# A change to a kernel

A Trainium2 kernel in Tile for eight cores. Each change is traced through the code before it is run; then its result is given, and at the end why.

## The inputs

From the reference program:

~~~python
kernel_name = 'mk_macaron_d1_jaxref_r8_862635'
~~~

The reference program's inputs, by name, type and shape, before any split over the cores:

~~~text
L0_attn_x: bfloat16 [4, 512, 128]
L0_attn_Wq: bfloat16 [128, 128]
L0_attn_Wk: bfloat16 [128, 128]
L0_attn_Wv: bfloat16 [128, 128]
L0_attn_Wo: bfloat16 [128, 128]
L0_ffn_Wqkv: bfloat16 [6, 128, 3072]
L0_ffn_q_scale: bfloat16 [6, 64]
L0_ffn_k_scale: bfloat16 [6, 64]
L0_ffn_Wo: bfloat16 [6, 1024, 128]
L0_ffn_ln_g: bfloat16 [6, 128]
L0_ffn_ln_b: bfloat16 [6, 128]
L0_ffn_W1: bfloat16 [6, 128, 682]
L0_ffn_b1: bfloat16 [6, 682]
L0_ffn_W2: bfloat16 [6, 341, 128]
L0_ffn_b2: bfloat16 [6, 128]
~~~

## The kernel

This version passes the check below.

~~~python
import numpy as np
import ml_dtypes
from concourse import bass, mybir
AF = mybir.ActivationFunctionType
OP = mybir.AluOpType
F32 = mybir.dt.float32
BF = mybir.dt.bfloat16
ACT = mybir.EngineType.Activation
RG = [list(range(8))]
DEPTH, HEADS, DH, INNER, DI = 6, 16, 64, 1024, 341
NT, HALO = 128, 32
NK = NT + HALO
DINC = [128, 128, 85]
def input_shard_spec():
    return {"L0_attn_x": ("core_a", ("core_b", "hbm"), None)}
def _tables():
    half = np.arange(0, 64, 2, dtype=np.float64)
    inv_freq = 1.0 / 10000.0 ** (half / 64)
    base = (half + 0.4 * 64) / (1.4 * 64)
    pos = np.arange(-HALO, NT, dtype=np.float64)
    ang = pos[None, :] * inv_freq[:, None]
    sc = base[:, None] ** ((pos[None, :] - 48.0) / 16.0)
    cos, sin = np.cos(ang), np.sin(ang)
    def rows(lo, hi):
        return np.concatenate([lo, hi, lo, hi], 0)
    qc = rows(cos * sc, cos * sc)
    qs = rows(-sin * sc, sin * sc)
    kc = rows(cos / sc, cos / sc)
    ks = rows(-sin / sc, sin / sc)
    return np.stack([qc, qs, kc, ks], 1)
def _bf(a):
    return np.ascontiguousarray(a).astype(ml_dtypes.bfloat16)
def _masks():
    kap = np.arange(64)
    q = np.arange(32)
    bad = ~((q[:, None] <= kap[None, :]) & (kap[None, :] <= q[:, None] + 32))
    m = np.zeros((2, 64, 128), np.float32)
    for s in range(2):
        for eo in range(2):
            for r in range(2):
                b = bad.copy()
                if s == 0 and eo == 0 and r == 0:
                    b = b | (kap[None, :] < 32)
                m[s, eo * 32:eo * 32 + 32, r * 64:r * 64 + 64] = np.where(b, -10000.0, 0.0)
    full = np.stack([m[0 if c % 4 == 0 else 1] for c in range(8)])
    return np.concatenate([full, full], 1)
def kernel(tc, ins, outs):
    nc = tc.nc
    V, S, G, T = nc.vector, nc.scalar, nc.gpsimd, nc.tensor
    pid_sp = nc.sync.partition_id()
    pid_v = nc.vector.partition_id()
    pid_g = nc.gpsimd.partition_id()
    with tc.tile_pool(name="cst", bufs=1) as cst, tc.tile_pool(name="wts", bufs=1) as wts, \
            tc.tile_pool(name="st", bufs=1) as st, tc.tile_pool(name="wk", bufs=2) as wk, \
            tc.psum_pool(name="ps", bufs=4) as ps, tc.psum_pool(name="ps2", bufs=1) as ps2:
        def pbank(b=0):
            return ps.tile([128, 512], F32, name="pb")
        S.preload_act_table_set("natural_log_exp_and_others")
        xin = cst.tile([128, 2, 128], BF, name="xin")
        nc.sync.dma_start(out=xin[:], in_=ins["L0_attn_x"].rearrange("b s h -> s b h"))
        eye = cst.tile([128, 128], BF, name="eye")
        nc.sync.dma_start(out=eye[:], in_=nc.inline_tensor(_bf(np.eye(128)), "c_eye")[:])
        cen = cst.tile([128, 128], BF, name="cen")
        nc.sync.dma_start(out=cen[:], in_=nc.inline_tensor(_bf(np.eye(128) - 1.0 / 128), "c_cen")[:])
        onesd = cst.tile([128, 128], BF, name="onesd")
        V.memset(onesd[:], 1.0 / 128)
        ones = cst.tile([128, 64], BF, name="ones")
        V.memset(ones[:], 1.0)
        flag = cst.tile([128, 1], F32, name="flag")
        fl = np.ones((8, 128, 1), np.float32)
        fl[0] = fl[4] = 0
        nc.sync.dma_start(out=flag[:], in_=nc.inline_tensor(fl, "c_flag")[bass.ds(pid_sp, 1)].rearrange("a p f -> (a p) f"))
        maskA = cst.tile([128, 128], BF, name="maskA")
        nc.sync.dma_start(out=maskA[:], in_=nc.inline_tensor(_bf(_masks()), "c_mask")[bass.ds(pid_sp, 1)].rearrange("a p f -> (a p) f"))
        eye2 = cst.tile([128, 64], BF, name="eye2")
        nc.sync.dma_start(out=eye2[:], in_=nc.inline_tensor(_bf(np.concatenate([np.eye(64)] * 2)), "c_eye2")[:])
        tab0 = cst.tile([128, 4, NK], BF, name="tab0")
        nc.sync.dma_start(out=tab0[:], in_=nc.inline_tensor(_bf(_tables()), "c_tab")[:])
        sel = np.zeros((128, 4, 8), np.float32)
        selT = np.zeros((128, 4, 128), np.float32)
        for hp in range(4):
            for e in range(2):
                sel[e * 64:e * 64 + 64, hp, 2 * hp + e] = 1
                selT[2 * hp + e, hp, e * 64:e * 64 + 64] = 1
        selt = cst.tile([128, 4, 8], BF, name="selt")
        nc.sync.dma_start(out=selt[:], in_=nc.inline_tensor(_bf(sel), "c_sel")[:])
        selTt = cst.tile([128, 4, 128], BF, name="selTt")
        nc.sync.dma_start(out=selTt[:], in_=nc.inline_tensor(_bf(selT), "c_selT")[:])
        indn = np.zeros((128, 2, 384), np.float32)
        for r in range(12):
            g, c = (r % 6) // 3, r % 3
            indn[r, g, 128 * c:128 * c + 128] = 1
        ind = cst.tile([128, 2, 384], BF, name="ind")
        nc.sync.dma_start(out=ind[:], in_=nc.inline_tensor(_bf(indn), "c_ind")[:])
        b_ln = cst.tile([128, 1], F32, name="b_ln")
        V.memset(b_ln[:], 1e-5)
        b_nrm = cst.tile([128, 1], F32, name="b_nrm")
        V.memset(b_nrm[:], 1e-24)
        b_att = cst.tile([128, 1], F32, name="b_att")
        V.memset(b_att[:], 1e-6)
        rowsd = {}
        for nm, n in (("L0_ffn_q_scale", 64), ("L0_ffn_k_scale", 64), ("L0_ffn_ln_g", 128),
                      ("L0_ffn_ln_b", 128), ("L0_ffn_b1", 2 * DI), ("L0_ffn_b2", 128)):
            t = cst.tile([DEPTH, n], BF, name="r" + nm)
            nc.scalar.dma_start(out=t[:], in_=ins[nm][:, :])
            rowsd[nm] = t
        srow = cst.tile([DEPTH, 4, 128], BF, name="srow")
        for i, nm in enumerate(("L0_ffn_q_scale", "L0_ffn_k_scale")):
            src = rowsd[nm]
            for e in range(2):
                V.tensor_copy(srow[:, 2 * i, 64 * e:64 * e + 64], src[:])
                V.tensor_copy(srow[:, 2 * i + 1, 64 * e:64 * e + 32], src[:, 32:64])
                V.tensor_copy(srow[:, 2 * i + 1, 64 * e + 32:64 * e + 64], src[:, 0:32])
        scol = cst.tile([128, 4, DEPTH], F32, name="scol")
        gcol = cst.tile([128, DEPTH], F32, name="gcol")
        bcol = cst.tile([128, DEPTH], BF, name="bcol")
        b2col = cst.tile([128, DEPTH], F32, name="b2col")
        b1col = cst.tile([128, 6, DEPTH], F32, name="b1col")
        V.memset(b1col[:], 0.0)
        pv = pbank()
        for i in range(4):
            T.matmul(pv[:, 6 * i:6 * i + 6], srow[:, i, :], eye[0:6, 0:6], start=True, stop=True)
        T.matmul(pv[:, 24:30], rowsd["L0_ffn_ln_g"][:], eye[0:6, 0:6], start=True, stop=True)
        T.matmul(pv[:, 30:36], rowsd["L0_ffn_ln_b"][:], eye[0:6, 0:6], start=True, stop=True)
        T.matmul(pv[:, 36:42], rowsd["L0_ffn_b2"][:], eye[0:6, 0:6], start=True, stop=True)
        for g in range(2):
            for c in range(3):
                o = g * DI + c * 128
                n = DINC[c]
                T.matmul(pv[0:n, 42 + 6 * (3 * g + c):48 + 6 * (3 * g + c)], rowsd["L0_ffn_b1"][:, o:o + n], eye[0:6, 0:6], start=True, stop=True)
        V.tensor_copy(scol[:], pv[:, 0:24].rearrange("p (a l) -> p a l", a=4))
        V.tensor_copy(gcol[:], pv[:, 24:30])
        V.tensor_copy(bcol[:], pv[:, 30:36])
        V.tensor_copy(b2col[:], pv[:, 36:42])
        for g in range(2):
            for c in range(3):
                n = DINC[c]
                V.tensor_copy(b1col[0:n, 3 * g + c, :], pv[0:n, 42 + 6 * (3 * g + c):48 + 6 * (3 * g + c)])
        W = {}
        def load_layer(l):
            wq = wts.tile([128, 3 * INNER], BF, name=f"wqkv{l}")
            nc.sync.dma_start(out=wq[:], in_=ins["L0_ffn_Wqkv"][l])
            wo = wts.tile([128, 8, 128], BF, name=f"wo{l}")
            nc.sync.dma_start(out=wo[:], in_=ins["L0_ffn_Wo"][l].rearrange("(a p) c -> p a c", p=128))
            w1r = wk.tile([128, 2 * DI], BF, name="w1r", bufs=1)
            nc.sync.dma_start(out=w1r[:], in_=ins["L0_ffn_W1"][l])
            w2 = wts.tile([128, 3, 128], BF, name=f"w2{l}")
            G.memset(w2[:, 2, :], 0.0)
            for c in range(3):
                nc.sync.dma_start(out=w2[0:DINC[c], c, :], in_=ins["L0_ffn_W2"][l, c * 128:c * 128 + DINC[c], :])
            W[l] = dict(wq=wq, wo=wo, w1r=w1r, w2=w2)
        def prep_layer(l):
            d = W[l]
            wq, w1r = d["wq"], d["w1r"]
            wp = wts.tile([128, 2 * INNER], BF, name=f"wp{l}")
            i4 = wq[:, 0:2 * INNER].rearrange("p (h a f) -> p h a f", a=2, f=32)
            o4 = wp[:].rearrange("p (h a f) -> p h a f", a=2, f=32)
            G.tensor_copy(o4[:, :, 0, :], i4[:, :, 1, :])
            G.tensor_copy(o4[:, :, 1, :], i4[:, :, 0, :])
            tab = wts.tile([128, 4, NK], BF, name=f"tbl{l}")
            for i in range(4):
                V.tensor_scalar(tab[:, i, :], tab0[:, i, :], scol[:, i, l:l + 1], None, OP.mult)
            w1 = wts.tile([128, 6, 128], BF, name=f"w1{l}")
            G.memset(w1[:, 2, :], 0.0)
            G.memset(w1[:, 5, :], 0.0)
            b1 = wts.tile([128, 6], F32, name=f"b1{l}")
            pb = pbank()
            for g in range(2):
                for c in range(3):
                    n, o = DINC[c], g * DI + c * 128
                    V.tensor_scalar(w1[:, 3 * g + c, 0:n], w1r[:, o:o + n], gcol[:, l:l + 1], None, OP.mult)
                    T.matmul(pb[0:n, 3 * g + c:3 * g + c + 1], w1r[:, o:o + n], bcol[:, l:l + 1], start=True, stop=True)
            V.tensor_copy(b1[:], b1col[:, :, l])
            for g in range(2):
                for c in range(3):
                    n = DINC[c]
                    V.tensor_tensor(b1[0:n, 3 * g + c:3 * g + c + 1], pb[0:n, 3 * g + c:3 * g + c + 1], b1[0:n, 3 * g + c:3 * g + c + 1], OP.add)
            b1h = wts.tile([128, 12], BF, name=f"b1h{l}")
            V.tensor_copy(b1h[:, 0:6], b1[:])
            V.tensor_tensor(b1h[:, 6:12], b1[:], b1h[:, 0:6], OP.subtract)
            pt = pbank()
            T.matmul(pt[0:12, 0:128], b1h[:], eye[:], start=True, stop=True)
            b1r = wts.tile([128, 128], BF, name=f"b1r{l}")
            G.memset(b1r[:], 0.0)
            V.tensor_copy(b1r[0:12, :], pt[0:12, 0:128])
            d.update(wp=wp, tab=tab, w1=w1, b1r=b1r)
        xT = {}
        for b in range(2):
            pt = pbank()
            T.matmul(pt[:, 0:128], xin[:, b, :], eye[:], start=True, stop=True)
            t = st.tile([128, 128], F32, name=f"xT{b}")
            V.tensor_copy(t[:], pt[:, 0:128])
            xT[b] = t
        def layernorm(b, xb, out_ap):
            pc = pbank(b)
            T.matmul(pc[:, 0:128], cen[:], xb, start=True, stop=True)
            sq = wk.tile([128, 128], BF, name="lnsq")
            S.activation(sq[:], pc[:, 0:128], AF.Square)
            pvv = pbank(b)
            T.matmul(pvv[:, 0:128], onesd[:], sq[:], start=True, stop=True)
            lv = wk.tile([128, 128], F32, name="lnv")
            S.activation(lv[:], pvv[:, 0:128], AF.Ln, bias=b_ln[:])
            rs = wk.tile([128, 128], F32, name="lnr")
            S.activation(rs[:], lv[:], AF.Exp, scale=-0.5)
            V.tensor_tensor(out_ap, pc[:, 0:128], rs[:], OP.mult)
        state = {}
        rrs = []
        for b in range(2):
            rrs.append([])
            for hf in range(2):
                t = st.tile([128, NT + NK], BF, name=f"rr{b}{hf}")
                V.memset(t[:], 0.0)
                rrs[b].append(t)
        xs_bufs, xs_turn = {}, {}
        for tag, n0 in (("xs", HALO), ("xf", 0)):
            for b in range(2):
                xs_bufs[tag, b] = []
                for i in range(2):
                    t = st.tile([128, n0 + NT + 1], BF, name=f"{tag}{b}{i}")
                    V.memset(t[:], 0.0)
                    xs_bufs[tag, b].append(t)
        def put_xs(b, x, n0, tag, mid):
            i = xs_turn[tag, b] = xs_turn.get((tag, b), 1) ^ 1
            xs = xs_bufs[tag, b][i]
            with tc.high_priority():
                G.tensor_copy(xs[0:64, n0:n0 + NT], x[0:64, :])
                G.tensor_copy(xs[64:128, n0 + 1:n0 + 1 + NT], x[64:128, :])
            return xs
        def exchange(b, xs, n0, width):
            msg = wk.tile([128, 8, width], BF, name=f"msg{width}{b}")
            lo = n0 + NT + 1 - width
            src = xs[:, lo:lo + width]
            with tc.collective(replica_groups=RG, shared_outs=[msg[:]], sems=1) as cc:
                (recv,) = cc.sems
                inc = cc.remote_dma_broadcast_einops(msg[:], src, remote_sem=recv, repeat="R p f -> S p R f")
                cc.wait_inc(recv, inc, acquire=[msg[:]])
            slot = bass.ds((pid_g + 7) % 8, 1)
            with tc.high_priority():
                if width > 1:
                    G.tensor_scalar(xs[:, 0:width - 1], msg[:, slot, 0:width - 1].rearrange("p a f -> p (a f)"), flag[:], None, OP.mult)
                G.tensor_scalar(xs[64:128, n0:n0 + 1], msg[64:128, slot, width - 1:width].rearrange("p a f -> p (a f)"), flag[64:128, :], None, OP.mult)
        def inter(gens, lag):
            t = [lag * i for i in range(len(gens))]
            live = list(range(len(gens)))
            now = 0.0
            while live:
                i = min(live, key=lambda k: t[k])
                if t[i] > now:
                    yield t[i] - now
                    now = t[i]
                try:
                    t[i] += next(gens[i])
                except StopIteration:
                    live.remove(i)
            if max(t) > now:
                yield max(t) - now
        def proj(w, off, hps, rhs, n, bank, c0):
            for i, hp in enumerate(hps):
                T.matmul(bank[:, c0 + n * i:c0 + n * i + n], w[:, off + 128 * hp:off + 128 * hp + 128], rhs, start=True, stop=True)
        def attn_half(hf, d, b, xs, qT, kT, vv, oT, hk, hsq):
            wq, wp, tab = d["wq"], d["wp"], d["tab"]
            own = xs[:, HALO:NK]
            hps = range(4 * hf, 4 * hf + 4)
            sq = wk.tile([128, 4, 2 * NT], BF, name=f"sq_{b}", bufs=1)
            def tb(i):
                return tab[:, i, HALO:NK].unsqueeze(1).to_broadcast([128, 4, NT])
            prods = []
            for s in range(2):
                pa, pb = pbank(b), pbank(b)
                proj(wq, s * INNER, hps, own, NT, pa, 0)
                proj(wp, s * INNER, hps, own, NT, pb, 0)
                qr = wk.tile([128, 4, NT], BF, name=f"qr{s}_{b}", bufs=1)
                S.copy(qr[:], pa[:].rearrange("p (a n) -> p a n", a=4))
                V.tensor_tensor(sq[:, :, s * NT:s * NT + NT], qr[:], qr[:], OP.mult)
                c = wk.tile([128, 4, NT], BF, name=f"rc{s}_{b}")
                sn = wk.tile([128, 4, NT], BF, name=f"rs{s}_{b}", bufs=1)
                V.tensor_tensor(sn[:], pb[:].rearrange("p (a n) -> p a n", a=4), tb(2 * s + 1), OP.mult)
                V.tensor_tensor(c[:], qr[:], tb(2 * s), OP.mult)
                V.tensor_tensor(c[:], c[:], sn[:], OP.add)
                prods.append(c)
                yield 2.5
            pn = pbank(b)
            for i in range(4):
                T.matmul(pn[0:8, 0:2 * NT], selt[:, i, :], sq[:, i, :], start=(i == 0), stop=(i == 3))
            for i in range(4):
                T.matmul(pn[0:8, 2 * NT:NT + NK], selt[:, i, :], hsq[:, 4 * hf + i, :], start=(i == 0), stop=(i == 3))
            lnn = wk.tile([8, NT + NK], F32, name=f"lnn_{b}", bufs=1)
            S.activation(lnn[:], pn[0:8, 0:NT + NK], AF.Ln, bias=b_nrm[0:8, :])
            rr = rrs[b][hf]
            S.activation(rr[0:8, :], lnn[:], AF.Exp, scale=-0.5)
            yield 2.0
            for (c0, n, src, dst) in ((0, NT, prods[0][:], qT[:, 4 * hf:4 * hf + 4, :]),
                                      (NT, NT, prods[1][:], kT[:, 4 * hf:4 * hf + 4, HALO:NK]),
                                      (2 * NT, HALO, hk[:, 4 * hf:4 * hf + 4, :], kT[:, 4 * hf:4 * hf + 4, 0:HALO])):
                pr = pbank(b)
                for i in range(4):
                    T.matmul(pr[:, n * i:n * i + n], selTt[:, i, :], rr[:, c0:c0 + n], start=True, stop=True)
                V.tensor_tensor(dst, src, pr[:, 0:4 * n].rearrange("p (a n) -> p a n", a=4), OP.mult)
            yield 2.0
            for eo in range(2):
                pvb = pbank(b)
                T.matmul(pvb[:], xs[:, 32 * eo:32 * eo + 128], wq[:, 2 * INNER + 512 * hf:2 * INNER + 512 * hf + 512], start=True, stop=True)
                S.copy(vv[:, eo, 512 * hf:512 * hf + 512], pvb[:])
            yield 2.0
            pS = ps2.tile([128, 2, 512], F32, name=f"pO{b}")
            for e in range(2):
                T.matmul(pS[:, e, 0:256].rearrange("p (a n) -> p a n", a=4), maskA[64 * e:64 * e + 64, :],
                         eye2[64 * e:64 * e + 64, :].unsqueeze(1).to_broadcast([64, 4, 64]), start=True, stop=True, tile_position=(64 * e, 0))
            for i, hp in enumerate(hps):
                for w in range(4):
                    r, eo = w // 2, w % 2
                    for e in range(2):
                        T.matmul(pS[64 * r:64 * r + 64, e, 64 * i + 32 * eo:64 * i + 32 * eo + 32],
                                 kT[64 * e:64 * e + 64, hp, 32 * w:32 * w + 64], qT[64 * e:64 * e + 64, hp, 32 * w:32 * w + 32],
                                 start=False, stop=True, tile_position=(64 * e, 64 * r), skip_group_check=True)
            pt = wk.tile([128, 2, 256], BF, name="pt")
            S.activation(pt[:], pS[:, :, 0:256], AF.Exp, scale=8.0)
            yield 2.0
            pO = pS
            for e in range(2):
                for r in range(2):
                    T.matmul(pO[64 * e:64 * e + 64, r, 256:512], ones[64 * r:64 * r + 64, :], pt[64 * r:64 * r + 64, e, :],
                             start=True, stop=True, tile_position=(64 * r, 64 * e))
            for i, hp in enumerate(hps):
                for eo in range(2):
                    for e in range(2):
                        for r in range(2):
                            T.matmul(pO[64 * e:64 * e + 64, r, 64 * i + 32 * eo:64 * i + 32 * eo + 32],
                                     vv[64 * r:64 * r + 64, eo, 64 * (2 * hp + e):64 * (2 * hp + e) + 64],
                                     pt[64 * r:64 * r + 64, e, 64 * i + 32 * eo:64 * i + 32 * eo + 32],
                                     start=True, stop=True, tile_position=(64 * r, 64 * e))
            ll = wk.tile([128, 2, 256], F32, name="ll")
            S.activation(ll[:], pO[:, :, 256:512], AF.Ln)
            rl = wk.tile([128, 2, 256], BF, name="rl")
            S.activation(rl[:], ll[:], AF.Exp, scale=-1.0)
            V.tensor_tensor(oT[:, 4 * hf:4 * hf + 4].rearrange("p a r n -> p r a n"),
                            pO[:, :, 0:256].rearrange("p r (a n) -> p r a n", a=4),
                            rl[:].rearrange("p r (a n) -> p r a n", a=4), OP.mult)
            yield 3.5
        def attn_layer(b, l):
            d = W[l]
            wq, wp, tab = d["wq"], d["wp"], d["tab"]
            x = state[b]
            xs = put_xs(b, x, HALO, "xs", False)
            exchange(b, xs, HALO, HALO + 1)
            yield 4.0
            own = xs[:, HALO:NK]
            qT = wk.tile([128, 8, NT], BF, name=f"qT{b}", bufs=1)
            kT = wk.tile([128, 8, NK], BF, name=f"kT{b}", bufs=1)
            vv = wk.tile([128, 2, INNER], BF, name=f"vv{b}", bufs=1)
            oT = wk.tile([128, 8, 2, 64], BF, name=f"oT{b}", bufs=1)
            ph, ph2 = pbank(b), pbank(b)
            proj(wq, INNER, range(8), xs[:, 0:HALO], HALO, ph, 0)
            proj(wp, INNER, range(8), xs[:, 0:HALO], HALO, ph2, 0)
            def tb8(i):
                return tab[:, i, 0:HALO].unsqueeze(1).to_broadcast([128, 8, HALO])
            hr = wk.tile([128, 8, HALO], BF, name=f"hr_{b}", bufs=1)
            hsq = wk.tile([128, 8, HALO], BF, name=f"hsq_{b}", bufs=1)
            hk = wk.tile([128, 8, HALO], BF, name=f"hk_{b}", bufs=1)
            hs = wk.tile([128, 8, HALO], BF, name=f"hs_{b}", bufs=1)
            S.copy(hr[:], ph[:, 0:256].rearrange("p (a n) -> p a n", a=8))
            V.tensor_tensor(hsq[:], hr[:], hr[:], OP.mult)
            V.tensor_tensor(hs[:], ph2[:, 0:256].rearrange("p (a n) -> p a n", a=8), tb8(3), OP.mult)
            V.tensor_tensor(hk[:], hr[:], tb8(2), OP.mult)
            V.tensor_tensor(hk[:], hk[:], hs[:], OP.add)
            yield 1.0
            yield from inter([attn_half(hf, d, b, xs, qT, kT, vv, oT, hk, hsq) for hf in range(2)], 4.0)
            with tc.high_priority():
                py = pbank(b)
                for hp in range(8):
                    T.matmul(py[:, 0:128], d["wo"][:, hp, :], oT[:, hp].rearrange("p r n -> p (r n)"), start=(hp == 0), stop=(hp == 7))
                xm = st.tile([128, 128], F32, name=f"xm{b}")
                V.tensor_tensor(xm[:], py[:, 0:128], x[:], OP.add)
            state[b] = xm
            yield 1.5
        def ffn_layer(b, l):
            d = W[l]
            x = state[b]
            xs = put_xs(b, x, 0, "xf", True)
            exchange(b, xs, 0, 1)
            yield 3.5
            xn = wk.tile([128, 128], BF, name="xn")
            with tc.high_priority():
                layernorm(b, xs[:, 0:NT], xn[:])
            yield 2.0
            with tc.high_priority():
                pa, pg = pbank(b), pbank(b)
                for g, pp in ((1, pg), (0, pa)):
                    T.matmul(pp[:, 0:384], d["b1r"][:], ind[:, g], start=True, stop=True)
                    for c in range(3):
                        T.matmul(pp[:, 128 * c:128 * c + 128], d["w1"][:, 3 * g + c, :], xn[:], start=False, stop=True, skip_group_check=True)
                gl = wk.tile([128, 3, 128], BF, name="gl")
                hh = wk.tile([128, 3, 128], BF, name="hh")
                with tc.high_priority(), tc.manual_schedule(engines={ACT}):
                    S.activation(gl[:], pg[:, 0:384].rearrange("p (c n) -> p c n", c=3), AF.Gelu)
                    S.preload_act_table_set("natural_log_exp_and_others")
                V.tensor_tensor(hh[:], pa[:, 0:384].rearrange("p (c n) -> p c n", c=3), gl[:], OP.mult)
            yield 2.5
            with tc.high_priority():
                py = pbank(b)
                for c in range(3):
                    T.matmul(py[:, 0:128], d["w2"][:, c, :], hh[:, c, :], start=(c == 0), stop=(c == 2))
                xo = st.tile([128, 128], F32, name=f"xo{b}")
                V.scalar_tensor_tensor(xo[:], py[:, 0:128], b2col[:, l:l + 1], x[:], OP.add, OP.add)
                state[b] = xo
            yield 1.5
        def tower(b, first):
            for l in range(DEPTH):
                yield from attn_layer(b, l)
                if first and b == 0 and l + 1 < DEPTH:
                    prep_layer(l + 1)
                yield from ffn_layer(b, l)
        def run2(mk, lag):
            for _ in inter([mk(0), mk(1)], lag):
                pass
        def start(b):
            xb = wk.tile([128, 128], BF, name="xb")
            V.tensor_copy(xb[:], xT[b][:])
            t = st.tile([128, 128], F32, name=f"xo{b}")
            layernorm(b, xb[:], t[:])
            state[b] = t
        def finish_tower(b):
            t = st.tile([128, 128], F32, name=f"xres{b}", bufs=2)
            V.scalar_tensor_tensor(t[:], state[b][:], 0.5, xT[b][:], OP.mult, OP.add)
            xT[b] = t
        load_layer(0)
        prep_layer(0)
        for l in range(1, DEPTH):
            load_layer(l)
        wqp = cst.tile([128, 16, 32], BF, name="wqp")
        wkp = cst.tile([128, 16, 32], BF, name="wkp")
        wop = cst.tile([128, 16, 32], BF, name="wop")
        wvT = cst.tile([128, 128], BF, name="wvT")
        woT = cst.tile([128, 4, 128], BF, name="woT")
        for t in (wqp, wkp, wop):
            G.memset(t[:], 0.0)
        def prep_mid():
            raw = {}
            for nm in ("q", "k", "v", "o"):
                t = cst.tile([128, 128], BF, name="raw" + nm)
                nc.sync.dma_start(out=t[:], in_=ins["L0_attn_W" + nm][:, :])
                raw[nm] = t
            for nm, dst in (("q", wqp), ("k", wkp)):
                p = pbank()
                T.matmul(p[:, 0:128], raw[nm][:], eye[:], start=True, stop=True)
                V.tensor_copy(dst[:, :, 0:8], p[:, 0:128].rearrange("p (h d) -> p h d", d=8))
            p = pbank()
            T.matmul(p[:, 0:128], raw["v"][:], eye[:], start=True, stop=True)
            V.tensor_copy(wvT[:], p[:, 0:128])
            V.tensor_copy(wop[:, :, 0:8], raw["o"][:].rearrange("p (h d) -> p h d", d=8))
            p = pbank()
            wo4 = wop[:].rearrange("p (c i) d -> p c (i d)", c=4)
            for c in range(4):
                T.matmul(p[:, 128 * c:128 * c + 128], wo4[:, c, :], eye[:], start=True, stop=True)
            V.tensor_copy(woT[:], p[:].rearrange("p (c n) -> p c n", c=4))
        def mid(b):
            xb = wk.tile([128, 128], BF, name="xb")
            V.tensor_copy(xb[:], xT[b][:])
            h1 = wk.tile([128, 128], BF, name=f"h1{b}")
            layernorm(b, xb[:], h1[:])
            yield 2.0
            hall = st.tile([128, 8, 128], BF, name=f"hall{b}")
            with tc.collective(replica_groups=RG, shared_outs=[hall[:]], sems=1) as cc:
                (recv,) = cc.sems
                inc = cc.remote_dma_broadcast_einops(hall[:], h1[:], remote_sem=recv, repeat="R p f -> S p R f")
                cc.wait_inc(recv, inc, acquire=[hall[:]])
            hk = st.tile([128, 512], BF, name=f"hk{b}")
            V.tensor_copy(hk[:].unsqueeze(1), hall[:].rearrange("p (g a) f -> p g (a f)", g=2)[:, bass.ds(pid_v // 4, 1), :])
            yield 2.0
            w4q = wqp[:].rearrange("p (c i) d -> p c (i d)", c=4)
            w4k = wkp[:].rearrange("p (c i) d -> p c (i d)", c=4)
            q4 = wk.tile([128, 4, 128], BF, name=f"q4{b}", bufs=1)
            k4 = wk.tile([128, 4, 512], BF, name="k4", tag=f"vv{b}", bufs=1)
            p = pbank(b)
            for c in range(4):
                T.matmul(p[:, 128 * c:128 * c + 128], w4q[:, c, :], h1[:], start=True, stop=True)
            V.tensor_copy(q4[:], p[:].rearrange("p (c n) -> p c n", c=4))
            for c in range(4):
                p = pbank(b)
                T.matmul(p[:], w4k[:, c, :], hk[:], start=True, stop=True)
                V.tensor_copy(k4[:, c, :], p[:])
            v4 = wk.tile([128, 4, 16, 32], BF, name=f"v4{b}", bufs=1)
            G.memset(v4[:], 0.0)
            p = pbank(b)
            for kt in range(4):
                T.matmul(p[:, 128 * kt:128 * kt + 128], hk[:, 128 * kt:128 * kt + 128], wvT[:], start=True, stop=True)
            V.tensor_copy(v4[:, :, :, 0:8], p[:].rearrange("p (k h d) -> p k h d", k=4, h=16))
            yield 2.0
            pO = ps2.tile([128, 2, 512], F32, name=f"pO{b}")
            with tc.high_priority(), tc.manual_schedule(engines={ACT}):
                for c in range(4):
                    for i in range(4):
                        p = pbank(b)
                        for kt in range(4):
                            T.matmul(p[:, 128 * kt:128 * kt + 128], k4[32 * i:32 * i + 32, c, 128 * kt:128 * kt + 128], q4[32 * i:32 * i + 32, c, :],
                                     start=True, stop=True, tile_position=(32 * i, 0))
                        sg = wk.tile([128, 4, 128], BF, name="sg")
                        S.activation(sg[:], p[:].rearrange("p (k n) -> p k n", k=4), AF.Sigmoid, scale=8.0 ** -0.5)
                        for kt in range(4):
                            T.matmul(pO[32 * i:32 * i + 32, 0, 128 * c:128 * c + 128], v4[:, kt, 4 * c + i, :], sg[:, kt, :],
                                     start=(kt == 0), stop=(kt == 3), tile_position=(0, 32 * i))
                        for kt in range(4):
                            T.matmul(pO[32 * i:32 * i + 32, 1, 128 * c:128 * c + 128], ones[:, 0:32], sg[:, kt, :],
                                     start=(kt == 0), stop=(kt == 3), tile_position=(0, 32 * i))
                ll = wk.tile([128, 512], F32, name="ll")
                S.preload_act_table_set("natural_log_exp_and_others")
                S.activation(ll[:], pO[:, 1, :], AF.Ln, bias=b_att[:])
            rl = wk.tile([128, 512], BF, name="rl")
            S.activation(rl[:], ll[:], AF.Exp, scale=-1.0)
            o4 = wk.tile([128, 4, 128], BF, name=f"o4{b}", bufs=1)
            V.tensor_tensor(o4[:].rearrange("p c n -> p (c n)"), pO[:, 0, :], rl[:], OP.mult)
            py = pbank(b)
            for c in range(4):
                T.matmul(py[:, 0:128], woT[:, c, :], o4[:, c, :], start=(c == 0), stop=(c == 3))
            t = st.tile([128, 128], F32, name=f"xres{b}", bufs=2)
            V.tensor_tensor(t[:], py[:, 0:128], xT[b][:], OP.add)
            xT[b] = t
            yield 2.0
        def whole(b):
            start(b)
            yield from tower(b, True)
            finish_tower(b)
            if b == 0:
                prep_mid()
            yield 2.0
            yield from mid(b)
            start(b)
            yield from tower(b, False)
            finish_tower(b)
            yield 2.0
        with tc.manual_schedule(engines={ACT, mybir.EngineType.PE, mybir.EngineType.DVE}):
            run2(whole, 14.0)
        fin = wk.tile([128, 2, 128], BF, name="fin")
        for b in range(2):
            xb = wk.tile([128, 128], BF, name="xb")
            V.tensor_copy(xb[:], xT[b][:])
            p = pbank()
            T.matmul(p[:, 0:128], xb[:], eye[:], start=True, stop=True)
            V.tensor_copy(fin[:, b, :], p[:, 0:128])
        fall = wk.tile([128, 8, 2, 128], BF, name="fall", tag="vv0", bufs=1)
        with tc.collective(replica_groups=RG, shared_outs=[fall[:]], sems=1) as cc:
            (recv,) = cc.sems
            inc = cc.remote_dma_broadcast_einops(fall[:], fin[:], remote_sem=recv, repeat="R p b f -> S p R b f")
            cc.wait_inc(recv, inc, acquire=[fall[:]])
        for r in range(8):
            g, j = r // 4, r % 4
            eng = nc.sync if r % 2 == 0 else nc.scalar
            eng.dma_start(out=outs[0][2 * g:2 * g + 2, 128 * j:128 * j + 128, :].rearrange("b s h -> s b h"), in_=fall[:, r, :, :])
~~~

## The check

Each version is built for the chip and then run in the instruction-level simulator with its race detector on. The run must end, and the outputs must be finite and agree with the reference within bounds. A version can fail by a data race, a semaphore race, a deadlock, NaN or inf, wrong values, a read of memory that it has not written, or a refusal by the build. The simulator fills memory that was never written with NaN and refuses most reads of bytes that still belong to an earlier tile. Tile gives a tile its slot at its first write; tiles of one tag take their slots in the order in which the code first writes them, while other ready work may be reordered; a deadlock over slots is found when the kernel is built.

## Change 1, to the kernel above

~~~diff
--- before.py
+++ after.py
@@ -11,6 +11,8 @@
 NT, HALO = 128, 32
 NK = NT + HALO
 DINC = [128, 128, 85]
+D_X, D_H, D_Q, D_K, D_N1, D_V, D_N2, D_S, D_F, D_O, D_L, D_G, D_W = 3.2, 0.8, 0.9, 2.2, 0.4, 1.8, 2.3, 1.9, 3.8, 1.3, 2.2, 3.6, 0.9
+D_LAG, D_OFF = 3.0, 16.0
 def input_shard_spec():
     return {"L0_attn_x": ("core_a", ("core_b", "hbm"), None)}
 def _tables():
@@ -261,24 +263,27 @@
             wq, wp, tab = d["wq"], d["wp"], d["tab"]
             own = xs[:, HALO:NK]
             hps = range(4 * hf, 4 * hf + 4)
-            sq = wk.tile([128, 4, 2 * NT], BF, name=f"sq_{b}", bufs=1)
+            sq = wk.tile([128, 4, 2 * NT], BF, name=f"sq_{b}", bufs=2)
             def tb(i):
                 return tab[:, i, HALO:NK].unsqueeze(1).to_broadcast([128, 4, NT])
-            prods = []
+            prods, parts = [], []
             for s in range(2):
                 pa, pb = pbank(b), pbank(b)
                 proj(wq, s * INNER, hps, own, NT, pa, 0)
                 proj(wp, s * INNER, hps, own, NT, pb, 0)
-                qr = wk.tile([128, 4, NT], BF, name=f"qr{s}_{b}", bufs=1)
+                qr = wk.tile([128, 4, NT], BF, name=f"qr{s}_{b}", bufs=2)
                 S.copy(qr[:], pa[:].rearrange("p (a n) -> p a n", a=4))
+                c = wk.tile([128, 4, NT], BF, name=f"rc{s}_{b}")
+                sn = wk.tile([128, 4, NT], BF, name=f"rs{s}_{b}", bufs=2)
+                V.tensor_tensor(sn[:], pb[:].rearrange("p (a n) -> p a n", a=4), tb(2 * s + 1), OP.mult)
                 V.tensor_tensor(sq[:, :, s * NT:s * NT + NT], qr[:], qr[:], OP.mult)
-                c = wk.tile([128, 4, NT], BF, name=f"rc{s}_{b}")
-                sn = wk.tile([128, 4, NT], BF, name=f"rs{s}_{b}", bufs=1)
-                V.tensor_tensor(sn[:], pb[:].rearrange("p (a n) -> p a n", a=4), tb(2 * s + 1), OP.mult)
+                parts.append((qr, c, sn))
+                prods.append(c)
+                yield (D_Q, D_K)[s]
+            def rotate(s):
+                qr, c, sn = parts[s]
                 V.tensor_tensor(c[:], qr[:], tb(2 * s), OP.mult)
                 V.tensor_tensor(c[:], c[:], sn[:], OP.add)
-                prods.append(c)
-                yield 2.5
             pn = pbank(b)
             for i in range(4):
                 T.matmul(pn[0:8, 0:2 * NT], selt[:, i, :], sq[:, i, :], start=(i == 0), stop=(i == 3))
@@ -288,7 +293,14 @@
             S.activation(lnn[:], pn[0:8, 0:NT + NK], AF.Ln, bias=b_nrm[0:8, :])
             rr = rrs[b][hf]
             S.activation(rr[0:8, :], lnn[:], AF.Exp, scale=-0.5)
-            yield 2.0
+            rotate(0)
+            yield D_N1
+            for eo in range(2):
+                pvb = pbank(b)
+                T.matmul(pvb[:], xs[:, 32 * eo:32 * eo + 128], wq[:, 2 * INNER + 512 * hf:2 * INNER + 512 * hf + 512], start=True, stop=True)
+                S.copy(vv[:, eo, 512 * hf:512 * hf + 512], pvb[:])
+            rotate(1)
+            yield D_V
             for (c0, n, src, dst) in ((0, NT, prods[0][:], qT[:, 4 * hf:4 * hf + 4, :]),
                                       (NT, NT, prods[1][:], kT[:, 4 * hf:4 * hf + 4, HALO:NK]),
                                       (2 * NT, HALO, hk[:, 4 * hf:4 * hf + 4, :], kT[:, 4 * hf:4 * hf + 4, 0:HALO])):
@@ -296,12 +308,7 @@
                 for i in range(4):
                     T.matmul(pr[:, n * i:n * i + n], selTt[:, i, :], rr[:, c0:c0 + n], start=True, stop=True)
                 V.tensor_tensor(dst, src, pr[:, 0:4 * n].rearrange("p (a n) -> p a n", a=4), OP.mult)
-            yield 2.0
-            for eo in range(2):
-                pvb = pbank(b)
-                T.matmul(pvb[:], xs[:, 32 * eo:32 * eo + 128], wq[:, 2 * INNER + 512 * hf:2 * INNER + 512 * hf + 512], start=True, stop=True)
-                S.copy(vv[:, eo, 512 * hf:512 * hf + 512], pvb[:])
-            yield 2.0
+            yield D_N2
             pS = ps2.tile([128, 2, 512], F32, name=f"pO{b}")
             for e in range(2):
                 T.matmul(pS[:, e, 0:256].rearrange("p (a n) -> p a n", a=4), maskA[64 * e:64 * e + 64, :],
@@ -315,7 +322,7 @@
                                  start=False, stop=True, tile_position=(64 * e, 64 * r), skip_group_check=True)
             pt = wk.tile([128, 2, 256], BF, name="pt")
             S.activation(pt[:], pS[:, :, 0:256], AF.Exp, scale=8.0)
-            yield 2.0
+            yield D_S
             pO = pS
             for e in range(2):
                 for r in range(2):
@@ -329,21 +336,21 @@
                                      vv[64 * r:64 * r + 64, eo, 64 * (2 * hp + e):64 * (2 * hp + e) + 64],
                                      pt[64 * r:64 * r + 64, e, 64 * i + 32 * eo:64 * i + 32 * eo + 32],
                                      start=True, stop=True, tile_position=(64 * r, 64 * e))
-            ll = wk.tile([128, 2, 256], F32, name="ll")
+            ll = wk.tile([128, 2, 256], F32, name="ll", bufs=1)
             S.activation(ll[:], pO[:, :, 256:512], AF.Ln)
             rl = wk.tile([128, 2, 256], BF, name="rl")
             S.activation(rl[:], ll[:], AF.Exp, scale=-1.0)
             V.tensor_tensor(oT[:, 4 * hf:4 * hf + 4].rearrange("p a r n -> p r a n"),
                             pO[:, :, 0:256].rearrange("p r (a n) -> p r a n", a=4),
                             rl[:].rearrange("p r (a n) -> p r a n", a=4), OP.mult)
-            yield 3.5
+            yield D_F
         def attn_layer(b, l):
             d = W[l]
             wq, wp, tab = d["wq"], d["wp"], d["tab"]
             x = state[b]
             xs = put_xs(b, x, HALO, "xs", False)
             exchange(b, xs, HALO, HALO + 1)
-            yield 4.0
+            yield D_X
             own = xs[:, HALO:NK]
             qT = wk.tile([128, 8, NT], BF, name=f"qT{b}", bufs=1)
             kT = wk.tile([128, 8, NK], BF, name=f"kT{b}", bufs=1)
@@ -363,8 +370,8 @@
             V.tensor_tensor(hs[:], ph2[:, 0:256].rearrange("p (a n) -> p a n", a=8), tb8(3), OP.mult)
             V.tensor_tensor(hk[:], hr[:], tb8(2), OP.mult)
             V.tensor_tensor(hk[:], hk[:], hs[:], OP.add)
-            yield 1.0
-            yield from inter([attn_half(hf, d, b, xs, qT, kT, vv, oT, hk, hsq) for hf in range(2)], 4.0)
+            yield D_H
+            yield from inter([attn_half(hf, d, b, xs, qT, kT, vv, oT, hk, hsq) for hf in range(2)], D_LAG)
             with tc.high_priority():
                 py = pbank(b)
                 for hp in range(8):
@@ -372,17 +379,17 @@
                 xm = st.tile([128, 128], F32, name=f"xm{b}")
                 V.tensor_tensor(xm[:], py[:, 0:128], x[:], OP.add)
             state[b] = xm
-            yield 1.5
+            yield D_O
         def ffn_layer(b, l):
             d = W[l]
             x = state[b]
             xs = put_xs(b, x, 0, "xf", True)
             exchange(b, xs, 0, 1)
-            yield 3.5
+            yield D_X
             xn = wk.tile([128, 128], BF, name="xn")
             with tc.high_priority():
                 layernorm(b, xs[:, 0:NT], xn[:])
-            yield 2.0
+            yield D_L
             with tc.high_priority():
                 pa, pg = pbank(b), pbank(b)
                 for g, pp in ((1, pg), (0, pa)):
@@ -395,7 +402,7 @@
                     S.activation(gl[:], pg[:, 0:384].rearrange("p (c n) -> p c n", c=3), AF.Gelu)
                     S.preload_act_table_set("natural_log_exp_and_others")
                 V.tensor_tensor(hh[:], pa[:, 0:384].rearrange("p (c n) -> p c n", c=3), gl[:], OP.mult)
-            yield 2.5
+            yield D_G
             with tc.high_priority():
                 py = pbank(b)
                 for c in range(3):
@@ -403,7 +410,7 @@
                 xo = st.tile([128, 128], F32, name=f"xo{b}")
                 V.scalar_tensor_tensor(xo[:], py[:, 0:128], b2col[:, l:l + 1], x[:], OP.add, OP.add)
                 state[b] = xo
-            yield 1.5
+            yield D_W
         def tower(b, first):
             for l in range(DEPTH):
                 yield from attn_layer(b, l)
@@ -469,7 +476,7 @@
             yield 2.0
             w4q = wqp[:].rearrange("p (c i) d -> p c (i d)", c=4)
             w4k = wkp[:].rearrange("p (c i) d -> p c (i d)", c=4)
-            q4 = wk.tile([128, 4, 128], BF, name=f"q4{b}", bufs=1)
+            q4 = wk.tile([128, 4, 128], BF, name="q4", tag=f"qT{b}", bufs=1)
             k4 = wk.tile([128, 4, 512], BF, name="k4", tag=f"vv{b}", bufs=1)
             p = pbank(b)
             for c in range(4):
@@ -479,7 +486,7 @@
                 p = pbank(b)
                 T.matmul(p[:], w4k[:, c, :], hk[:], start=True, stop=True)
                 V.tensor_copy(k4[:, c, :], p[:])
-            v4 = wk.tile([128, 4, 16, 32], BF, name=f"v4{b}", bufs=1)
+            v4 = wk.tile([128, 4, 16, 32], BF, name="v4", tag=f"kT{b}", bufs=1)
             G.memset(v4[:], 0.0)
             p = pbank(b)
             for kt in range(4):
@@ -487,27 +494,28 @@
             V.tensor_copy(v4[:, :, :, 0:8], p[:].rearrange("p (k h d) -> p k h d", k=4, h=16))
             yield 2.0
             pO = ps2.tile([128, 2, 512], F32, name=f"pO{b}")
-            with tc.high_priority(), tc.manual_schedule(engines={ACT}):
-                for c in range(4):
-                    for i in range(4):
-                        p = pbank(b)
-                        for kt in range(4):
-                            T.matmul(p[:, 128 * kt:128 * kt + 128], k4[32 * i:32 * i + 32, c, 128 * kt:128 * kt + 128], q4[32 * i:32 * i + 32, c, :],
-                                     start=True, stop=True, tile_position=(32 * i, 0))
-                        sg = wk.tile([128, 4, 128], BF, name="sg")
-                        S.activation(sg[:], p[:].rearrange("p (k n) -> p k n", k=4), AF.Sigmoid, scale=8.0 ** -0.5)
-                        for kt in range(4):
-                            T.matmul(pO[32 * i:32 * i + 32, 0, 128 * c:128 * c + 128], v4[:, kt, 4 * c + i, :], sg[:, kt, :],
-                                     start=(kt == 0), stop=(kt == 3), tile_position=(0, 32 * i))
-                        for kt in range(4):
-                            T.matmul(pO[32 * i:32 * i + 32, 1, 128 * c:128 * c + 128], ones[:, 0:32], sg[:, kt, :],
-                                     start=(kt == 0), stop=(kt == 3), tile_position=(0, 32 * i))
-                ll = wk.tile([128, 512], F32, name="ll")
-                S.preload_act_table_set("natural_log_exp_and_others")
-                S.activation(ll[:], pO[:, 1, :], AF.Ln, bias=b_att[:])
+            for c in range(4):
+                for i in range(4):
+                    p = pbank(b)
+                    for kt in range(4):
+                        T.matmul(p[:, 128 * kt:128 * kt + 128], k4[32 * i:32 * i + 32, c, 128 * kt:128 * kt + 128], q4[32 * i:32 * i + 32, c, :],
+                                 start=True, stop=True, tile_position=(32 * i, 0))
+                    sg = wk.tile([128, 4, 128], BF, name="sg")
+                    S.activation(sg[:], p[:].rearrange("p (k n) -> p k n", k=4), AF.Sigmoid, scale=8.0 ** -0.5)
+                    for kt in range(4):
+                        T.matmul(pO[32 * i:32 * i + 32, 0, 128 * c:128 * c + 128], v4[:, kt, 4 * c + i, :], sg[:, kt, :],
+                                 start=(kt == 0), stop=(kt == 3), tile_position=(0, 32 * i))
+                    for kt in range(4):
+                        T.matmul(pO[32 * i:32 * i + 32, 1, 128 * c:128 * c + 128], ones[:, 0:32], sg[:, kt, :],
+                                 start=(kt == 0), stop=(kt == 3), tile_position=(0, 32 * i))
+                if c % 2 == 1:
+                    S.preload_act_table_set("natural_log_exp_and_others")
+                    yield 8.0
+            ll = wk.tile([128, 512], F32, name="ll", bufs=1)
+            S.activation(ll[:], pO[:, 1, :], AF.Ln, bias=b_att[:])
             rl = wk.tile([128, 512], BF, name="rl")
             S.activation(rl[:], ll[:], AF.Exp, scale=-1.0)
-            o4 = wk.tile([128, 4, 128], BF, name=f"o4{b}", bufs=1)
+            o4 = wk.tile([128, 4, 128], BF, name="o4", tag=f"oT{b}", bufs=1)
             V.tensor_tensor(o4[:].rearrange("p c n -> p (c n)"), pO[:, 0, :], rl[:], OP.mult)
             py = pbank(b)
             for c in range(4):
@@ -529,7 +537,7 @@
             finish_tower(b)
             yield 2.0
         with tc.manual_schedule(engines={ACT, mybir.EngineType.PE, mybir.EngineType.DVE}):
-            run2(whole, 14.0)
+            run2(whole, D_OFF)
         fin = wk.tile([128, 2, 128], BF, name="fin")
         for b in range(2):
             xb = wk.tile([128, 128], BF, name="xb")
~~~

### Trace

1. The diff by hunk.
 - Hunk 1: adds float constants `D_*`, `D_LAG = 3.0`, `D_OFF = 16.0`.
 - Hunk 2: in `attn_half`, tags `sq_{b}`, `qr{s}_{b}`, `rs{s}_{b}` go from one slot to two. The two ops on `c` move into `rotate(s)`, and `sn` is computed before `sq`.
 - Hunks 3 and 4: `rotate(0)` follows the `rr` Exp. The `vv` block and `rotate(1)` move ahead of the `pr` block. The yields change.
 - Hunks 5 and 6: `ll` goes to one slot, with new yields after scores and PV.
 - Hunks 7 to 11: yields in `attn_layer` and `ffn_layer`; half lag 4.0 to 3.0.
 - Hunks 12 and 13: `q4`, `v4` move to tags `qT{b}`, `kT{b}`.
 - Hunk 14: the `mid` loop loses its inner `manual_schedule` and `high_priority`, gains a table preload and `yield 8.0` after c=1 and c=3; `ll` has one slot; `o4` moves to tag `oT{b}`.
 - Hunk 15: tower offset 14.0 to 16.0.

2. Do the yields alter data? They are virtual times that `inter` uses to pick which generator traces next. Under `manual_schedule(engines={ACT, PE, DVE})` they fix the code order of those three engines. A deadlock therefore needs a tile whose slot is freed only by an instruction later in that order.

3. Times inside one layer. Half 0 traces s=0 at 0, s=1 at 0.9, norms at 3.1, `vv` at 3.5, `pr` at 5.3, scores at 7.6, PV at 9.5, end 13.3. Half 1 is 3.0 later: 3.0, 3.9, 6.1, 6.5, 8.3, 10.6, 12.5, 16.3.

4. `pO{b}` has one slot in `ps2`. Does half 1 write `pS` before half 0 has read its own? Half 0's PV matmuls and its final `V.tensor_tensor(oT...)` trace at 9.5, and half 1's mask matmul traces at 10.6. The margin is 1.1, and the other tower inserts work without reordering these two. The wait points at an earlier instruction, so no cycle arises.

5. `sq_{b}`: half 0 writes at 0 and 0.9 and the `pn` matmuls read at 3.1. Half 1 writes `sq` at 3.0, before that read. The new `bufs=2` takes it. The next layer's half 0 is the third tile, long after 3.1.

6. `qr0` and `rs0`: written at 0, read by `rotate(0)` at 3.1, while half 1 writes its own at 3.0. Two live, two slots. `qr1` and `rs1`: written 0.9, read at 3.5; half 1 writes at 3.9, so one live. `rc0` is first written at 3.1 by `rotate(0)` and read at 5.3, half 1's at 6.1; `rc1` likewise 3.5, 5.3, 6.5. Default two slots suffice.

7. Is `c` read before it is written? `prods[0][:]` enters the `pr` loop at 5.3, after `rotate(0)` and `rotate(1)` at 3.1 and 3.5. `rotate` reads `parts`, filled by the loop over s. Every byte of `c` is written by `V.tensor_tensor(c[:], qr[:], ...)`. The moved `vv` block reads only `xs` and `wq`, both ready, and PV reads `vv` at 9.5. That question closes on those lines.

8. The `pb` tag has four banks. Each tile's reader (`S.copy(qr)`, the `sn` op, `S.copy(vv)`, the `pr` product, the sigmoid) traces in the same stage as its matmuls, with no yield between. The largest simultaneous need is two, as for `pa, pb`. Four pool banks plus two `pO` tiles of two banks make eight.

9. Tags shared by both towers. `ll` with one slot: Ln writes and the very next ACT op reads it, in `attn_half` and in `mid` alike, where the yield stands before the Ln. The same-engine dependency is Tile's to guard. `pt`: live for 1.9 in each half, halves 3.0 apart, so one per tower and two slots. `xn` is live across `yield D_L` and `hh` across `yield D_G`, one per tower, two slots each. `rl` and `sg` are consumed within their stages.

10. Shared tags in `mid`. `q4` in `qT0` (1024 of 2048 bytes) is first written after the last layer's score matmuls. `v4` in `kT0` raises that slot from 2560 to 4096 bytes. `G.memset(v4[:], 0.0)` can run only once `kT0` is released by scores traced far earlier; the memset covers all bytes before `[..., 0:8]` is filled. `o4` in `oT0` follows the `wo` matmuls. The second tower's `qT0`, `kT0`, `oT0` come after `mid` ends. All are per b, so tower 1 never meets them.

11. The new yields inside `mid`. `pO{b}` stays live across them, and tower 1 uses its own `pO1`. Each score group of 4 kt finishes before a yield. A later c's `start=True` clears bits in the bank and quadrant but not data, as the Trainium skill's PSUM page states, and earlier columns are finished, so they stand. Could the activation table be wrong? After `S.preload_act_table_set(...)` at c=1, tower 1 runs, then Sigmoid at c=2. The ScalarE page states that the compiler places a load before every activation that needs one; the first Sigmoid already has no explicit preload. ACT order stays fixed by the outer block.

12. Cross-tower dictionaries. `prep_layer(1)` traces at 3.2+0.8+16.3+1.3 = 21.6; tower 1 reaches layer 1 at 16 + 31.5 = 47.5. The last, `prep_layer(5)`, traces near 147.6 against 173.5. `prep_mid` runs when tower 0 ends, near 189, and `mid(1)` starts after 205.

13. Space, bytes per partition, 32-byte rounding.
 - `cst`: 14976.
 - `wts`: 6144+2048+768+4096+1280+1536+32+32+256 = 16192, times 6 = 97152.
 - `st`: 1024+2304+1408+1152+1024+1024+2048+4096+2048 = 16128.
 - `wk`: `w1r`, layernorm and messages 6240; `sq`, `qr`, `rc`, `rs` 8192 each = 32768; `lnn` 2304; `qT` 4096, `kT` 8192, `vv` 8192, `oT` 4096; halo tiles 4096; `pt`, `ll`, `rl` 6144; `xn`, `gl`, `hh`, `xb`, `h1`, `sg`, `fin` 8192. Sum 84320.
 - Total 212576 against 208 KiB = 212992: 416 bytes spare. The growth is 12288 for second slots plus 3072 for `kT`, less 2048 for `ll` and 12288 for the three retagged tiles: 1024 net. It fits, narrowly, if the usable size is that figure, which the SBUF page gives as approximate.

14. Exchanges keep their code and static order on all cores; `xs` still alternates between two buffers, and no wait was removed.

15. Weighing: no slot, order or initialisation fault survives. The riskiest new access is half 1's `qr0` write at 3.0, ahead of half 0's read at 3.1, closed by the `bufs=2` lines. The remaining doubt is the 416-byte margin. The forecast is a pass.

Verdict before the run: it passes the check (chance of passing: 84 in 100).

### Result

The version passed the check.

## Why change 1 passed

A near version deadlocked:

~~~text
concourse.bass_interp.DeadlockException: Deadlock detected!
Tile w1r_302 (needed by I-303, InstDMACopy from kernel.py::148) is waiting for a slot of tag 'w1r' (without tag= or offset=, a tile's tag is its name) of pool 'wk' (bufs=1); all of that tag's slots are held by w1r_291.
Tile rs0_0_454 (needed by I-455, InstTensorTensor from kernel.py::278) is waiting for a slot of tag 'rs0_0' (without tag= or offset=, a tile's tag is its name) of pool 'wk' (bufs=1); all of that tag's slots are held by rs0_0_421.
[cut]
~~~

From that version to this one:

~~~diff
--- before.py
+++ after.py
@@ -264,5 +264,5 @@
             own = xs[:, HALO:NK]
             hps = range(4 * hf, 4 * hf + 4)
-            sq = wk.tile([128, 4, 2 * NT], BF, name=f"sq_{b}", bufs=1)
+            sq = wk.tile([128, 4, 2 * NT], BF, name=f"sq_{b}", bufs=2)
             def tb(i):
                 return tab[:, i, HALO:NK].unsqueeze(1).to_broadcast([128, 4, NT])
@@ -275,5 +275,5 @@
                 S.copy(qr[:], pa[:].rearrange("p (a n) -> p a n", a=4))
                 c = wk.tile([128, 4, NT], BF, name=f"rc{s}_{b}")
-                sn = wk.tile([128, 4, NT], BF, name=f"rs{s}_{b}", bufs=1)
+                sn = wk.tile([128, 4, NT], BF, name=f"rs{s}_{b}", bufs=2)
                 V.tensor_tensor(sn[:], pb[:].rearrange("p (a n) -> p a n", a=4), tb(2 * s + 1), OP.mult)
                 V.tensor_tensor(sq[:, :, s * NT:s * NT + NT], qr[:], qr[:], OP.mult)
@@ -337,5 +337,5 @@
                                      pt[64 * r:64 * r + 64, e, 64 * i + 32 * eo:64 * i + 32 * eo + 32],
                                      start=True, stop=True, tile_position=(64 * r, 64 * e))
-            ll = wk.tile([128, 2, 256], F32, name="ll")
+            ll = wk.tile([128, 2, 256], F32, name="ll", bufs=1)
             S.activation(ll[:], pO[:, :, 256:512], AF.Ln)
             rl = wk.tile([128, 2, 256], BF, name="rl")
@@ -512,5 +512,5 @@
                     S.preload_act_table_set("natural_log_exp_and_others")
                     yield 8.0
-            ll = wk.tile([128, 512], F32, name="ll")
+            ll = wk.tile([128, 512], F32, name="ll", bufs=1)
             S.activation(ll[:], pO[:, 1, :], AF.Ln, bias=b_att[:])
             rl = wk.tile([128, 512], BF, name="rl")
~~~

The place most likely to break is the overlap of the two halves. The change moves `V.tensor_tensor(c[:], qr[:], tb(2 * s), OP.mult)` and the add of `sn` into `rotate(s)`, called after the norms, and cuts the half lag to `D_LAG` = 3.0. Half 0 runs `rotate(0)` at 0.9 + 2.2 = 3.1, but half 1 writes its own `sn` and `sq` for s=0 at 3.0. The outer `manual_schedule` lists PE, ACT and DVE, so on the Vector queue half 1's write of `sn` stands before the `rotate(0)` that would free half 0's tile. With one slot that is a cycle.

The near version shows it: `rs0_0_454`, needed by the `InstTensorTensor` I-455, waits for tag `rs0_0` (bufs=1), held by `rs0_0_421`. The line `sn = wk.tile(..., name=f"rs{s}_{b}", bufs=2)` removes this wait. `sq_{b}` overlaps too, but half 0's `pn` matmuls, which read `sq` at 3.1, are on PE and do not stand behind half 1's write on the Vector queue, so one slot there would be a wait and not a cycle; the same diff gives it two slots. The `w1r_302` wait is likely a consequence: `prep_layer` stands later in the blocked order.

The one-slot `ll` is safe because its only reader, the Exp, is the next ACT instruction.

On a chip. No chip run of this version is shown, and a pass in the simulator leaves that open.

The trace in hindsight. The forecast was right. Step 6 decided it: it sets half 1's writes at 3.0 against half 0's reads at 3.1 and closes them with two slots.
Step 6 leaves out that the add in `rotate(0)` also reads `rc0` at 3.1; its last read is the `pr` product at 5.3, as the step says, so the two-slot result stands.
Step 12 holds on a recount: one layer sums to 21.6 for attention plus 3.2 + 2.2 + 3.6 + 0.9 = 9.9, which is 31.5, so tower 1 reaches layer 1 at 47.5.
False in step 1: the hunk numbers from 7 on. The printed diff has 14 hunks, not 15: the yields and the half lag are in 7 to 10, but for the first yield of `attn_layer`, which is in 6; `q4` and `v4` are in 11 and 12, the `mid` loop in 13 and the tower offset in 14. No later step rests on those numbers. The pass settles the doubt about the 416-byte margin for the build.

To carry over. When a change delays a tile's last read or shortens the lag between two interleaved generators under a fixed engine order, list each tile's first write and last read by virtual time and compare the most live at once with its tag's slots.
